# A change to a kernel

A Trainium2 kernel in raw Bass. Each change is traced through the code before it is run; then its result is given, and at the end why.

## The inputs

From the reference program:

~~~python
kernel_name = 'mk_perceiver_d2_seqx_r2_d7f2dc'
~~~

The reference program's inputs, by name, type and shape:

~~~text
x: float32 [1, 512, 512]
ctx_1024: float32 [1, 8192, 512]
mask_S2_ik0: int32 [8192]
L0_xattn_qkv_w: float32 [1536, 512]
L0_xattn_proj_w: float32 [512, 512]
L0_xattn_proj_b: float32 [512]
L0_attn_sin: float32 [2048, 32]
L0_attn_cos: float32 [2048, 32]
L0_attn_decay: float32 [16, 2, 1]
L0_attn_Wq: float32 [512, 512]
L0_attn_Wv: float32 [512, 512]
L0_attn_Wo: float32 [512, 512]
L0_attn_Wg: float32 [512, 512]
L0_attn_ln_g: float32 [512]
L0_attn_ln_b: float32 [512]
L0_ffn_w_gate: float32 [1536, 512]
L0_ffn_w_up: float32 [1536, 512]
L0_ffn_w_down: float32 [512, 1536]
L1_xattn_Wq: float32 [512, 512]
L1_xattn_Wkv: float32 [64, 512]
L1_xattn_Wc: float32 [512, 512]
L1_attn_W_in: float32 [2320, 512]
L1_attn_conv_w: float32 [1280, 4]
L1_attn_conv_b: float32 [1280]
L1_attn_dt_bias: float32 [16]
L1_attn_A_log: float32 [16]
L1_attn_D: float32 [16]
L1_attn_norm_w: float32 [1024]
L1_attn_W_out: float32 [512, 1024]
L1_ffn_w1: float32 [2048, 512]
L1_ffn_conv_w: float32 [2048, 1, 3]
L1_ffn_conv_b: float32 [2048]
L1_ffn_w2: float32 [512, 2048]
~~~

## The kernel

This version passes the check below. Parts that the changes do not touch are left out, as marked.

~~~python
from contextlib import ExitStack
import concourse.bass as bass
from concourse import mybir
F32 = mybir.dt.float32
F16 = mybir.dt.float16
BF16 = mybir.dt.bfloat16
I32 = mybir.dt.int32
U32 = mybir.dt.uint32
ALU = mybir.AluOpType
ACT = mybir.ActivationFunctionType
AX = mybir.AxisListType
RMAX = bass.bass_isa.ReduceOp.max
RADD = bass.bass_isa.ReduceOp.add
P = 128
D = 512
DT = D // P
N = 512
NT = N // P
M = 8192
MT = M // P
CH = 4
NCH = MT // CH
PAIRS = NCH // 2
EPS = 1e-5
ROUND = 12582912.0
FF0 = 1536
F0T = FF0 // P
QB = 32
ATT_H = 16
DH = D // ATT_H
SSM_H = 16
SSM_P = 64
SSM_I = SSM_H * SSM_P
SSM_N = 128
CONV = SSM_I + 2 * SSM_N
CVT = CONV // P
IT = SSM_I // P
PROJ = 2 * SSM_I + 2 * SSM_N + SSM_H
FF1 = 2048
F1T = FF1 // P
NEG = -1e30
Q_SCALE = float(D // 8) ** -0.5
def layout(v, np):
    def arr(name):
        return np.asarray(v[name])
    def blocks32(w):
        o, i = w.shape
        return w.reshape(o // QB, QB, i // P, P // QB, QB).transpose(3, 1, 2, 0, 4).reshape(P, (i // P) * o)
    def columns(x):
        return x.reshape(-1, P).T
    ctx = arr("ctx_1024")[0]
    qkv = arr("L0_xattn_qkv_w")
    wkv = arr("L1_xattn_Wkv")
    w_in = arr("L1_attn_W_in")
    out = {
# ... lines 56 to 65 left out
        "ffnB": np.concatenate([blocks32(arr("L0_ffn_w_" + n)).reshape(P, 4, FF0) for n in ("gate", "up", "down")],
                               axis=1).transpose(1, 0, 2),
        "Wq1T": arr("L1_xattn_Wq").T,
        "Wk1T": np.tile(wkv[:DH].T, (1, P // DH)), "Wv1T": wkv[DH:].T,
        "Wc1T": arr("L1_xattn_Wc").T,
        "WinT": w_in.T,
        "convw": arr("L1_attn_conv_w").reshape(CVT, P, 4).transpose(1, 0, 2), "convb": columns(arr("L1_attn_conv_b")),
# ... lines 73 to 80 left out
def perceiver_kernel(nc, a, out, stages=6):
    ctx = ExitStack()
    with ctx:
        def sb(name, shape, dt):
            return ctx.enter_context(nc.sbuf_tensor(name, shape, dt))
        def sem(name):
            return ctx.enter_context(nc.semaphore(name))
        X = sb("X", [P, NT, D], F32)
        XN = sb("XN", [P, NT, D], F32)
        XT = sb("XT", [P, DT, N], F32)
        IDENT = sb("IDENT", [P, P], F32)
        ONES = sb("ONES", [P, P], F32)
        MEANW = sb("MEANW", [P, P], F32)
        UPPER = sb("UPPER", [P, P], F32)
        IDENTB = sb("IDENTB", [P, P], BF16)
        FUTUREB = sb("FUTUREB", [P, P], BF16)
        ZROW = sb("ZROW", [1, D], F16)
        MASKI = sb("MASKI", [P, MT], I32)
        MASK = sb("MASK", [P, MT], F32)
        W_RECIP = sb("W_RECIP", [P, 8], F32)
        W_MEAN = sb("W_MEAN", [P, 2], F32)
        MASKC = sb("MASKC", [P, 2, CH], F32)
        EPSC = sb("EPSC", [P, 1], F32)
        STATS = sb("STATS", [P, NT, 6], F32)
        MV = sb("MV", [P, NT, 2], F32)
        STD = sb("STD", [P, NT], F32)
        RSTD = sb("RSTD", [P, NT], F32)
        COLS = sb("COLS", [P, 64], F32)
        SM = sb("SM", [P, 64], F32)
        arena = sb("arena", [P, 178 * 256], F32)
        PS = ctx.enter_context(nc.psum_tensor("PS", [P, 8, 512], F32))
        def view(at, shape, dt=F32):
            size = 2 if dt in (F16, BF16) else 4
            n = 1
            for s in shape:
                n *= s
            v = arena[:, at // 4:(at + n * size) // 4]
            if dt != F32:
                v = v.bitcast(dt)
            if len(shape) == 1:
                return v
            if len(shape) == 2:
                return v.rearrange("p (a b) -> p a b", a=shape[0])
            return v.rearrange("p (a b c) -> p a b c", a=shape[0], b=shape[1])
        K = 1024
        def marks(*names):
            return {name: n + 1 for n, name in enumerate(names)}
        PE_MARK = marks("s0_close", "s0_den", "s1_mean", "s1_var", "s4_dt_psum", "s5_row_psum", "s5_col_psum")
        DVE_MARK = marks("s0_mask", "s1_rstd", "w_scale", "s3_memidx", "s4_dtb", "s4_dta", "s5_xinv", "s5_row", "s5_amb2")
        ACT_MARK = marks("s1_std", "s4_softplus", "s4_rms")
        POOL_MARK = marks("s0_primed", "const_ready", "s1_wall", "s3_primed", "s3_iota", "s4_pad", "s5_pad", "s5_amb")
        pe_marks = sem("pe_marks")
        dve_marks = sem("dve_marks")
# ... lines 134 to 150 left out
        dve_order = sem("dve_order")
# ... lines 152 to 154 left out
        def settle(eng):
            eng.sem_inc(settled, 1)
        def norm_tile(dve, stage, t):
            n = NT * stage + t + 1
            dve.bn_stats(STATS[:, t, :], X[:, t, :]).then_inc(ln_stats, 1)
            dve.wait_ge(ln_stats, n)
            dve.bn_aggr(MV[:, t, :], STATS[:, t, :]).then_inc(ln_var, 1)
            dve.wait_ge(ln_std, n)
            dve.reciprocal(RSTD[:, t:t + 1], STD[:, t:t + 1]).then_inc(ln_rstd, 1)
            dve.wait_ge(ln_rstd, n)
            return dve.tensor_scalar(XN[:, t, :], X[:, t, :], MV[:, t, 0:1], RSTD[:, t:t + 1],
                                     ALU.subtract, ALU.mult)
        def norm_act(act, stage):
            for t in range(NT):
                act.wait_ge(ln_var, NT * stage + t + 1)
                act.activation(STD[:, t:t + 1], MV[:, t, 1:2], ACT.Sqrt, bias=EPSC[:, 0:1]).then_inc(ln_std, 1)
        def add_tile(dve, stage, t):
            dve.wait_ge(out_psum, NT * stage + t + 1)
            dve.tensor_tensor(X[:, t, :], PS[:, 4 + t, :], X[:, t, :], ALU.add).then_inc(x_done, 1)
            dve.wait_ge(x_done, NT * stage + t + 1)
        def turn_tile(pe, stage, t):
            pe.wait_ge(ln_xn, NT * stage + t + 1)
            for c in range(DT):
                ins = pe.transpose(PS[:, c, t * P:(t + 1) * P], XN[:, t, c * P:(c + 1) * P], IDENT[:, :])
                if t == NT - 1:
                    ins.then_inc(xt_psum, 1)
        def transpose_x_act(act, stage):
            for c in range(DT):
                act.wait_ge(xt_psum, DT * stage + c + 1)
                act.copy(XT[:, c, :], PS[:, c, :]).then_inc(xt_ready, 1)
        class Order:
            def __init__(self, eng, s):
                self.eng, self.s, self.n = eng, s, 0
            def add(self, n):
                self.n += n
            def __call__(self, ins):
                self.n += 1
                ins.then_inc(self.s, 1)
                self.eng.wait_ge(self.s, self.n)
            def note(self, ins):
                self.n += 1
                ins.then_inc(self.s, 1)
            def wait(self):
                self.eng.wait_ge(self.s, self.n)
        ST = view(0, [MT, N])
        CR = view(128 * K, [2, CH, 512])
        CHI = view(144 * K, [2, CH, 512], F16)
        CLO = view(152 * K, [2, CH, 512], F16)
        QHI = view(160 * K, [DT, N], F16)
        QLO = view(164 * K, [DT, N], F16)
        PHI = view(160 * K, [CH, N], F16)
        PLO = view(172 * K, [CH, N], F16)
        PSUMS = view(164 * K, [N])
        RUNMAX = view(168 * K, [N])
        COLMAX = view(170 * K, [N])
        WQ = view(0, [DT, D])
        WK = view(8 * K, [DT, D])
        WQK = view(16 * K, [DT, D])
        PROJT = XN
        WVT = XT
        O = view(0, [NT, D])
        Z = view(8 * K, [DT, D])
        BIAS = view(16 * K, [D])
# ... lines 218 to 244 left out
        BANKS = 8
        AHEAD_SPLIT = 2
        AHEAD_TILES = CH + 1
        AHEAD_BANK = BANKS
# ... lines 249 to 475 left out
        RW = view(18 * K, [4, DT, D])
        STATE = view(50 * K, [DT, N])
        SQ = STATE
        Y = view(58 * K, [DT, N])
        GATE = view(66 * K, [DT, N])
        RSTDB = view(74 * K, [N])
        WABS = view(0, [2, 2048])
        LAM, LNG, LNB = SM[:, 0:DT], SM[:, DT:2 * DT], SM[:, 2 * DT:3 * DT]
# ... lines 484 to 491 left out
        def s1_loads(sp):
            for n, name in enumerate(("WvT", "WqT", "WgT", "WoT")):
                sp.dma_start(RW[:, n], a[name].rearrange("(t p) c -> p t c", p=P)).then_inc(w_in[1], 16)
            for dst, name in ((LAM, "lam"), (LNG, "lng"), (LNB, "lnb")):
                sp.dma_start(dst, a[name]).then_inc(w_in[1], 16)
        def s1_pool(pool, link):
            scale_pieces(pool, 0, 10)
            pool.wait_ge(s1_abs, 8)
            pool.partition_all_reduce(COLS[:, 56:64], COLS[:, 48:56], P, RADD).then_inc(pool_marks, 1)
# ... lines 501 to 524 left out
        def s1_dve(dve, link):
# ... lines 526 to 544 left out
            for e in range(DT):
                link(dve.scalar_tensor_tensor(out=Y[:, e, :], in0=Y[:, e, :], scalar=LNG[:, e:e + 1], in1=RSTDB,
                                              op0=ALU.mult, op1=ALU.mult))
                dve.scalar_tensor_tensor(out=Y[:, e, :], in0=Y[:, e, :], scalar=LNB[:, e:e + 1], in1=GATE[:, e, :],
                                         op0=ALU.add, op1=ALU.mult).then_inc(s1_mod, 1)
            requantise(dve, link, 9)
            dve.wait_ge(pool_marks, POOL_MARK["s1_wall"])
            link(dve.tensor_reduce(W_MEAN[:, :], COLS[:, 56:64].rearrange("p (w n) -> p w n", w=2), AX.X, ALU.add))
            link(dve.tensor_scalar(W_MEAN[:, :], W_MEAN[:, :], 1.0 / (FF1 * D), 1e-5, ALU.mult, ALU.max))
            dve.reciprocal(W_RECIP[:, :].rearrange("p (w n) -> p w n", w=2),
                           W_MEAN[:, :].unsqueeze(2).to_broadcast([P, 2, 4])).then_inc(dve_marks, 1)
            for t in range(NT):
                add_tile(dve, 1, t)
                link(norm_tile(dve, 2, t))
                dve.tensor_reduce(TILE_MAG[:, 0, t:t + 1], XN[:, t, :], AX.X, ALU.max,
                                  apply_absolute_value=True).then_inc(s2_tmag, 1)
        def s1_pe(pe):
            pe.wait_ge(w_in[1], 7 * 16)
# ... lines 563 to 575 left out
            for e in range(DT):
                ins = pe.matmul(PS[:, 4, :], MEANW[:, :], Y[:, e, :], start=(e == 0), stop=(e == DT - 1))
            ins.then_inc(pe_marks, 1)
            for e in range(DT):
                pe.wait_ge(s1_sq, e + 1)
                ins = pe.matmul(PS[:, 5, :], MEANW[:, :], SQ[:, e, :], start=(e == 0), stop=(e == DT - 1))
            ins.then_inc(pe_marks, 1)
            pe.wait_ge(s1_mod, DT)
            for t in range(NT):
# ... lines 585 to 588 left out
        UP = view(0, [F0T, N])
        GT = view(24 * K, [F0T, N])
        SG = view(48 * K, [F0T, N])
        PIECE = FF0
        PIECES = 3 * F0T * D // PIECE
        FRAW = view(76 * K, [4, PIECE])
        NBLK = PIECE // QB
        BSC = view(100 * K, [PIECES, NBLK])
        BRC = view(102 * K + 512, [PIECES, NBLK])
        FW = view(106 * K, [3, F0T * D])
        FWP = view(106 * K, [PIECES, PIECE])
        GTW = FW[:, 0].rearrange("p (t o) -> p t o", t=DT)
        UPW = FW[:, 1].rearrange("p (t o) -> p t o", t=DT)
        DNW = FW[:, 2].rearrange("p (t o) -> p t o", t=F0T)
        TILE_MAG = view(105 * K, [2, F0T])
        SLICES = 3
        PER = F0T // SLICES
        AM = COLS[:, 8:13]
        AR = COLS[:, 16:21]
        SC = COLS[:, 24:29]
        RC = COLS[:, 32:37]
# ... lines 610 to 630 left out
        def s2_loads(sp):
            for p in range(PIECES):
                if p >= 4:
                    sp.wait_ge(s2_w, p - 3)
                sp.dma_start(FRAW[:, p % 4, :], a["ffnB"][p]).then_inc(s2_raw[p % 4], 16)
# ... lines 636 to 650 left out
        def scale_pieces(pool, start, end):
            for p in range(start, end):
                w = FRAW[:, p % 4, :].rearrange("p (k s) -> p k s", s=QB)
                pool.wait_ge(s2_brc, p + 1)
                pool.tensor_tensor(w, w, BRC[:, p, :].unsqueeze(2).to_broadcast([P, NBLK, QB]),
                                   ALU.mult).then_inc(s2_scaled, 1)
        def add_round(act, p):
            act.wait_ge(s2_scaled, p + 1)
            act.activation(FRAW[:, p % 4, :], FRAW[:, p % 4, :], ACT.Copy, bias=ROUND).then_inc(s2_rounded, 1)
        def tiles(v, k):
            return v[:, k * PER:(k + 1) * PER, :]
        def s2_pool(pool, link):
            for n in range(4):
                if n == 1:
                    scale_pieces(pool, 10, PIECES)
                pool.wait_ge(s2_mag, n + 1)
                pool.partition_all_reduce(AR[:, n:n + 1], AM[:, n:n + 1], P, RMAX).then_inc(s2_all, 1)
            pool.wait_ge(s2_scale, 4)
            for k in range(SLICES):
                link(pool.tensor_scalar(tiles(UP, k), tiles(UP, k), RC[:, 3:4], ROUND, ALU.mult, ALU.add))
                pool.tensor_scalar(tiles(UP, k), tiles(UP, k), -ROUND, SC[:, 3:4], ALU.add, ALU.mult).then_inc(s2_up_q, 1)
            pool.wait_ge(s2_mag, 5)
            pool.partition_all_reduce(AR[:, 4:5], AM[:, 4:5], P, RMAX).then_inc(s2_all, 1)
        def take_up(act, start, end):
            for g in range(start, end):
                act.wait_ge(s2_up_psum, g + 1)
                act.copy(UP[:, g, :], PS[:, (F0T + g) % 8, :]).then_inc(s2_up, 1)
# ... lines 678 to 704 left out
        def s2_dve(dve, link):
            def scale_of(n, last=None):
                dve.wait_ge(s2_all, n + 1)
                if last is not None:
                    link(dve.tensor_scalar(AR[:, n:n + 1], AR[:, n:n + 1], SC[:, last:last + 1], None, ALU.mult))
                link(dve.tensor_scalar(SC[:, n:n + 1], AR[:, n:n + 1], 1.0 / 32767.0, 1e-12, ALU.mult, ALU.max))
                if last is None:
                    dve.reciprocal(RC[:, n:n + 1], SC[:, n:n + 1]).then_inc(s2_scale, 1)
                else:
                    link(dve.reciprocal(RC[:, n:n + 1], SC[:, n:n + 1]))
                    dve.tensor_scalar(RC[:, n:n + 1], RC[:, n:n + 1], SC[:, last:last + 1], None,
                                      ALU.mult).then_inc(s2_scale, 1)
                dve.wait_ge(s2_scale, n + 1)
# ... lines 718 to 723 left out
            def tile_magnitude(n, v, g, copied):
                dve.wait_ge(copied, g + 1)
                dve.tensor_reduce(TILE_MAG[:, n, g:g + 1], v[:, g, :], AX.X, ALU.max,
                                  apply_absolute_value=True).then_inc(s2_tmag, 1)
# ... lines 728 to 750 left out
            dve.wait_ge(s2_tmag, NT + F0T + 8 + SLICES)
            dve.tensor_reduce(AM[:, 2:3], TILE_MAG[:, 0, 0:SLICES], AX.X, ALU.max).then_inc(s2_mag, 1)
            scale_of(2)
            for g in range(8, F0T):
                tile_magnitude(1, UP, g, s2_up)
            dve.wait_ge(s2_tmag, NT + 2 * F0T + SLICES)
            dve.tensor_reduce(AM[:, 3:4], TILE_MAG[:, 1, :], AX.X, ALU.max).then_inc(s2_mag, 1)
            scale_of(3)
            for k in range(SLICES):
# ... lines 760 to 763 left out
                dve.tensor_reduce(TILE_MAG[:, 1, k:k + 1], tiles(GT, k), AX.XY, ALU.max,
                                  apply_absolute_value=True).then_inc(s2_tmag, 1)
            dve.wait_ge(s2_tmag, NT + 2 * F0T + 2 * SLICES)
            dve.tensor_reduce(AM[:, 4:5], TILE_MAG[:, 1, 0:SLICES], AX.X, ALU.max).then_inc(s2_mag, 1)
            scale_of(4, last=2)
            for k in range(SLICES):
# ... lines 770 to 775 left out
        def s2_pe(pe):
            for t in range(NT):
                turn_tile(pe, 2, t)
            for n, (w, psum) in enumerate(((GTW, s2_gt_psum), (UPW, s2_up_psum))):
                pe.wait_ge(s2_w, 4 * n + 4)
                for g in range(F0T):
                    at = n * F0T + g
                    if at >= 8:
                        if at - 8 < F0T:
                            pe.wait_ge(s2_gt, at - 7)
                        else:
                            pe.wait_ge(s2_up, at - 7 - F0T)
                    for c in range(DT):
                        if at == 0:
# ... lines 790 to 803 left out
        W12B = view(53 * K, [8, 2048], BF16)
        WQ1 = view(86 * K, [DT, D])
        WK1 = view(94 * K, [DT, P])
        WV1 = view(96 * K, [DT, DH])
        WC1 = view(97 * K, [DT, D])
        CR3 = view(106 * K, [2, CH, 512])
        CHI3 = view(122 * K, [2, CH, 512], F16)
        CLO3 = view(130 * K, [2, CH, 512], F16)
        QHI3 = view(138 * K, [DT, N], F16)
        QLO3 = view(142 * K, [DT, N], F16)
        QS = view(146 * K, [DT, N])
        TRAW = view(154 * K, [2048])
        TMID = view(162 * K, [2048])
        TOP8 = view(170 * K, [2, NT, 8])
        IDX8 = view(171 * K, [2, NT, 8], U32)
        TOPV = view(172 * K, [NCH, NT])
        TOPI = view(172 * K + 512, [NCH, NT])
        FROM_END = view(173 * K, [NCH, NT], I32)
        FROM_ENDF = view(173 * K + 512, [NCH, NT])
        BEST = view(174 * K, [NT])
        MEMIDX = view(174 * K + 64, [NT], U32)
        NMAX = view(174 * K + 512, [NT * ATT_H])
        RS3 = view(175 * K, [NT * ATT_H])
        MEM = view(106 * K, [NT, D])
        MEMT = view(114 * K, [DT, N])
        MKT = view(122 * K, [N])
        MVAL = view(124 * K, [NT, DH])
        PB = view(126 * K, [6, N])
        ATTT = view(138 * K, [DT, N])
        PTB = view(154 * K, [2, NT, N])
        UNITS = NT * ATT_H
        LAG = 4
# ... lines 836 to 853 left out
        s3_kv = sem("s3_kv")
# ... lines 855 to 918 left out
            def turn(u):
                h, t = u // NT, u % NT
                act.wait_ge(s3_pt_psum, u + 1)
                if h >= 2:
                    act.wait_ge(s3_pv, h - 1)
                act.copy(PTB[:, h % 2, :, t * P:(t + 1) * P],
                         PS[:, 4 + u % 2, :].rearrange("p (m l) -> p m l", m=NT)).then_inc(s3_pt[1], 1)
# ... lines 926 to 941 left out
        def s3_dve(dve, link):
# ... lines 943 to 945 left out
            with dve.Fori(0, PAIRS) as i:
# ... lines 947 to 961 left out
                dve.wait_ge(s3_clip, i + 2)
                dve.tensor_scalar(TMID, TMID, -1.0, ROUND, ALU.max, ALU.add).then_inc(s3_whole, 1)
                dve.wait_ge(s3_whole, i + 1)
                dve.tensor_scalar(W12B[:, i, :], TMID, ROUND, None, ALU.subtract).then_inc(s3_tern, 1)
# ... lines 966 to 971 left out
            link(dve.tensor_reduce(BEST, TOPI.rearrange("p c t -> p t c"), AX.X, ALU.max))
            dve.tensor_scalar(MEMIDX, BEST, -1.0, float(M), ALU.mult, ALU.add).then_inc(dve_marks, 1)
            dve.wait_ge(s3_kv_psum, 2)
            dve.tensor_copy(MKT, PS[:, 4, :]).then_inc(s3_kv, 1)
            dve.tensor_copy(MVAL.rearrange("p a b -> p (a b)"), PS[:, 5, 0:NT * DH]).then_inc(s3_kv, 1)
            def turn(u):
                h, t = u // NT, u % NT
                dve.wait_ge(s3_pt_psum, u + 1)
                if h >= 2:
                    dve.wait_ge(s3_pv, h - 1)
                dve.tensor_copy(PTB[:, h % 2, :, t * P:(t + 1) * P],
                                PS[:, 4 + u % 2, :].rearrange("p (m l) -> p m l", m=NT)).then_inc(s3_pt[0], 1)
            for u in range(UNITS + LAG):
                if u < UNITS:
                    dve.wait_ge(s3_logits, u + 1)
                    dve.tensor_reduce(NMAX[:, u:u + 1], PS[:, u % 4, :], AX.X, ALU.max,
                                      negate=True).then_inc(s3_nmax, 1)
                if 1 <= u <= UNITS:
                    dve.wait_ge(s3_p, u)
# ... lines 991 to 996 left out
        def s3_pe(pe):
# ... lines 998 to 1031 left out
            ins.then_inc(s3_kv_psum, 1)
            for t in range(NT):
                for c in range(DT):
                    ins = pe.matmul(PS[:, 5, t * DH:(t + 1) * DH], MEMT[:, c, t * P:(t + 1) * P], WV1[:, c, :],
                                    start=(c == 0), stop=(c == DT - 1))
            ins.then_inc(s3_kv_psum, 1)
            pe.wait_ge(s3_kv, 2)
            def logits(u):
                h, t = u // NT, u % NT
                rows = slice(DH * (h % 4), DH * (h % 4) + DH)
                if u >= 4:
                    pe.wait_ge(s3_p, u - 3)
                pe.matmul(PS[:, u % 4, :], QS[rows, h // 4, t * P:(t + 1) * P], MKT[rows, :],
                          start=True, stop=True).then_inc(s3_logits, 1)
            def turn(u):
                pe.wait_ge(s3_pn, u + 1)
                if u >= 2:
                    pe.wait_ge(s3_pt[u % 2], u // 2)
                for m in range(NT):
                    ins = pe.transpose(PS[:, 4 + u % 2, m * P:(m + 1) * P], PB[:, u % 6, m * P:(m + 1) * P],
                                       IDENT[:, :])
                ins.then_inc(s3_pt_psum, 1)
            def weigh(h):
                pe.wait_ge(s3_pt[0], 2 * h + 2)
                pe.wait_ge(s3_pt[1], 2 * h + 2)
                if h >= 8:
                    pe.wait_ge(s3_attt, h // 4 - 1)
                for m in range(NT):
                    ins = pe.matmul(PS[DH * (h % 4):DH * (h % 4) + DH, 6 + (h // 4) % 2, :], MVAL[:, m, :],
                                    PTB[:, h % 2, m, :], start=(m == 0), stop=(m == NT - 1))
                ins.then_inc(s3_pv, 1)
# ... lines 1063 to 1078 left out
        WIN = view(0, [DT, PROJ])
        WOUT = view(37 * K, [IT, D])
        XBC = view(85 * K, [CVT, N + 3])
        CV = view(106 * K, [CVT, N])
        ZG = view(127 * K, [NT, SSM_I])
        YS = view(143 * K, [NT, SSM_I])
        DTX = view(85 * K, [SSM_I])
        WDTX = view(89 * K, [SSM_I])
        DECAY = view(93 * K, [SSM_H, P])
        BNAT = view(163 * K, [P])
        HS = view(101 * K, [SSM_I])
        TMP = view(159 * K, [SSM_I])
        YT = view(106 * K, [IT, N])
        SMALL = 164 * K
        CONVW = view(SMALL, [CVT, 4])
        CONVB = view(SMALL + 256, [CVT])
        DTB = view(SMALL + 512, [SSM_H])
        ALOG = view(SMALL + 768, [SSM_H])
        SSMD = view(SMALL + 1024, [SSM_H])
        NORMW = view(SMALL + 1280, [IT])
        DTV = view(SMALL + 1536, [NT, SSM_H])
        DTA = view(SMALL + 1792, [NT, SSM_H])
        DTE = view(SMALL + 2048, [NT, SSM_H])
        LA = view(SMALL + 2304, [3, SSM_H])
        ELA = view(SMALL + 2560, [3, SSM_H])
        NLA = view(SMALL + 2816, [SSM_H])
        MS = view(SMALL + 3072, [NT])
        RMS = view(SMALL + 3328, [NT])
# ... lines 1107 to 1124 left out
        s4_hs = sem("s4_hs")
# ... lines 1126 to 1129 left out
        s4_yt = sem("s4_yt")
        def heads(v, n=SSM_H):
            return v.rearrange("p (h c) -> p h c", h=n)
        def s4_loads(sp):
            sp.dma_start(WIN, a["WinT"].rearrange("(t p) c -> p t c", p=P)).then_inc(w_in[4], 16)
            sp.dma_start(WOUT, a["WoutT"].rearrange("(t p) c -> p t c", p=P)).then_inc(w_in[4], 16)
        def s4_sp(sp):
            sp.wait_ge(x_done, NT * 4)
            for dst, name in ((CONVW, "convw"), (CONVB, "convb"), (NORMW, "normw")):
                sp.dma_start(dst, a[name]).then_inc(small_in, 16)
            for dst, name in ((DTB, "dtb"), (ALOG, "alog"), (SSMD, "ssmd")):
                sp.dma_start(dst, a[name].partition_broadcast(P)).then_inc(small_in, 16)
        def s4_pool(pool, link):
            pool.wait_ge(x_done, NT * 4)
            pool.memset(XBC[:, :, 0:3], 0.0).then_inc(pool_marks, 1)
        def s4_act(act, link):
            transpose_x_act(act, 4)
            act.wait_ge(dve_marks, DVE_MARK["s4_dtb"])
            link(act.activation(DTE, DTV, ACT.Abs))
            link(act.activation(DTE, DTE, ACT.Exp, scale=-1.0))
# ... lines 1150 to 1152 left out
            for g in range(CVT + 2):
# ... lines 1154 to 1156 left out
                if g >= 2:
                    act.wait_ge(s4_conv, g - 1)
                    act.activation(CV[:, g - 2, :], CV[:, g - 2, :], ACT.Silu).then_inc(s4_cv, 1)
            for g in range(2 * NT):
                act.wait_ge(s4_z_psum, g + 1)
                act.activation(ZG[:, g // 2, (g % 2) * 512:(g % 2 + 1) * 512], PS[:, 4 + g % 2, :],
                               ACT.Silu).then_inc(s4_z, 1)
            for q in range(NT):
                act.wait_ge(s4_la, q + 1)
                act.activation(ELA, LA, ACT.Exp).then_inc(s4_ela, 1)
                if q:
                    act.wait_ge(s4_intra, q)
# ... lines 1169 to 1174 left out
            for q in range(NT):
                act.wait_ge(s4_ys, q + 1)
                act.activation(ZG[:, q, :], YS[:, q, :], ACT.Square, accum_out=MS[:, q:q + 1]).then_inc(s4_ms, 1)
                act.wait_ge(s4_ms, q + 1)
            act.activation(RMS, MS, ACT.Sqrt, scale=1.0 / SSM_I, bias=EPSC[:, 0:1]).then_inc(act_marks, 1)
            for c in range(IT):
                act.wait_ge(s4_yt_psum, c + 1)
# ... lines 1182 to 1185 left out
        def s4_dve(dve, link):
            dve.wait_ge(small_in, 6 * 16)
            dve.wait_ge(pe_marks, PE_MARK["s4_dt_psum"])
            dve.tensor_tensor(DTV, PS[:, 6, 0:NT * SSM_H].rearrange("p (t h) -> p t h", t=NT),
                              DTB.unsqueeze(1).to_broadcast([P, NT, SSM_H]), ALU.add).then_inc(dve_marks, 1)
            dve.wait_ge(act_marks, ACT_MARK["s4_softplus"])
            link(dve.scalar_tensor_tensor(out=DTV, in0=DTV, scalar=0.0, in1=DTE, op0=ALU.max, op1=ALU.add))
            link(dve.tensor_scalar(ALOG, ALOG, -1.0, None, ALU.mult))
            dve.tensor_tensor(DTA, DTV, ALOG.unsqueeze(1).to_broadcast([P, NT, SSM_H]), ALU.mult).then_inc(dve_marks, 1)
            dve.wait_ge(pool_marks, POOL_MARK["s4_pad"])
            for g in range(CVT):
# ... lines 1197 to 1204 left out
                    else:
                        ins.then_inc(s4_conv, 1)
            dve.wait_ge(s4_conv, CVT)
            dve.memset(HS, 0.0).then_inc(s4_hs, 1)
            for q in range(NT):
                dve.wait_ge(s4_small, q + 1)
                if q:
                    dve.wait_ge(s4_decay, 4 * q)
                link(dve.tensor_copy(LA[:, 0, :], PS[:, 2, P:P + SSM_H]))
                link(dve.tensor_copy(LA[:, 2, :], PS[:, 2, P + SSM_H:P + 2 * SSM_H]))
                link(dve.tensor_scalar(NLA, LA[:, 0, :], -1.0, None, ALU.mult))
                dve.tensor_tensor(LA[:, 1, :], LA[:, 2, :], LA[:, 0, :], ALU.subtract).then_inc(s4_la, 1)
                link(dve.tensor_copy(BNAT, PS[:, 2, 0:P]))
                xs = PS[:, 0:2, :].rearrange("p a (h c) -> p (a h) c", c=SSM_P)
                link(dve.tensor_tensor(heads(DTX), xs, DTV[:, q, :].unsqueeze(2).to_broadcast([P, SSM_H, SSM_P]),
                                       ALU.mult))
                dve.tensor_tensor(heads(YS[:, q, :]), xs, SSMD.unsqueeze(2).to_broadcast([P, SSM_H, SSM_P]),
                                  ALU.mult).then_inc(s4_read, 1)
                dve.wait_ge(s4_ela, q + 1)
                dve.tensor_tensor(heads(WDTX), heads(DTX), ELA[:, 1, :].unsqueeze(2).to_broadcast([P, SSM_H, SSM_P]),
                                  ALU.mult).then_inc(s4_wdtx, 1)
                for g in range(4):
                    dve.wait_ge(s4_decay, 4 * q + g + 1)
                    dve.tensor_tensor(DECAY[:, 4 * g:4 * g + 4, :], DECAY[:, 4 * g:4 * g + 4, :],
                                      PS[:, 3, 0:P].unsqueeze(1).to_broadcast([P, 4, P]), ALU.mult).then_inc(s4_mix, 1)
                dve.wait_ge(s4_read, q + 1)
                dve.wait_ge(s4_intra, q + 1)
                link(dve.tensor_tensor(YS[:, q, :], PS[:, 0:2, :].rearrange("p a b -> p (a b)"), YS[:, q, :], ALU.add))
                if q:
                    dve.wait_ge(s4_inter, q)
                    link(dve.tensor_tensor(heads(TMP), PS[:, 4:6, :].rearrange("p a (h c) -> p (a h) c", c=SSM_P),
                                           ELA[:, 0, :].unsqueeze(2).to_broadcast([P, SSM_H, SSM_P]), ALU.mult))
                    link(dve.tensor_tensor(YS[:, q, :], YS[:, q, :], TMP, ALU.add))
                dve.wait_ge(s4_z, 2 * q + 2)
                dve.tensor_tensor(YS[:, q, :], YS[:, q, :], ZG[:, q, :], ALU.mult).then_inc(s4_ys, 1)
                dve.wait_ge(s4_hs, q + 1)
                link(dve.tensor_tensor(heads(HS), heads(HS), ELA[:, 2, :].unsqueeze(2).to_broadcast([P, SSM_H, SSM_P]),
                                       ALU.mult))
                dve.wait_ge(s4_state, q + 1)
                dve.tensor_tensor(HS, HS, PS[:, 6:8, :].rearrange("p a b -> p (a b)"), ALU.add).then_inc(s4_hs, 1)
            dve.wait_ge(act_marks, ACT_MARK["s4_rms"])
            link(dve.reciprocal(RMS, RMS))
            for q in range(NT):
                dve.tensor_scalar(YS[:, q, :], YS[:, q, :], RMS[:, q:q + 1], None, ALU.mult).then_inc(s4_yn, 1)
            for t in range(NT):
                add_tile(dve, 4, t)
                quantise_row_tile(dve, link, t)
        def s4_pe(pe):
            pe.wait_ge(w_in[4], 2 * 16)
            for t in range(NT):
                for c in range(DT):
                    if t == 0:
                        pe.wait_ge(xt_ready, DT * 4 + c + 1)
                    ins = pe.matmul(PS[:, 6, t * SSM_H:(t + 1) * SSM_H], XT[:, c, t * P:(t + 1) * P],
                                    WIN[:, c, PROJ - SSM_H:PROJ], start=(c == 0), stop=(c == DT - 1))
            ins.then_inc(pe_marks, 1)
            for g in range(CVT):
                if g >= 4:
# ... lines 1263 to 1267 left out
            for g in range(2 * NT):
# ... lines 1269 to 1273 left out
                                    WIN[:, c, half * 512:(half + 1) * 512], start=(c == 0), stop=(c == DT - 1))
                ins.then_inc(s4_z_psum, 1)
            pe.wait_ge(dve_marks, DVE_MARK["s4_dta"])
            pe.wait_ge(s4_cv, CVT)
            pe.wait_ge(s4_z, 2 * NT)
            for q in range(NT):
                cols = slice(q * P, (q + 1) * P)
                if q:
                    pe.wait_ge(s4_ys, q)
                    pe.wait_ge(s4_hs, q + 1)
                for c in range(IT):
                    pe.transpose(PS[:, c // 4, (c % 4) * P:(c % 4 + 1) * P], CV[:, c, cols], IDENT[:, :])
                pe.transpose(PS[:, 2, 0:P], CV[:, IT, cols], IDENT[:, :])
                pe.matmul(PS[:, 2, P:P + SSM_H], UPPER[:, :], DTA[:, q, :], start=True, stop=True)
                pe.matmul(PS[:, 2, P + SSM_H:P + 2 * SSM_H], ONES[:, :], DTA[:, q, :], start=True, stop=True)
                pe.matmul(PS[:, 3, 0:P], CV[:, IT, cols], CV[:, IT + 1, cols], start=True, stop=True).then_inc(s4_small, 1)
                for g in range(4):
                    for h in range(4):
                        at = PS[:, 4 + g, h * P:(h + 1) * P]
                        pe.matmul(at, IDENTB[:, :], FUTUREB[:, :], start=True, stop=False)
# ... lines 1294 to 1296 left out
                pe.wait_ge(s4_read, q + 1)
                for h in range(SSM_H):
                    pe.wait_ge(s4_mix, 4 * q + h // 4 + 1)
                    ins = pe.matmul(PS[:, h // 8, (h % 8) * SSM_P:(h % 8 + 1) * SSM_P], DECAY[:, h, :],
                                    DTX[:, h * SSM_P:(h + 1) * SSM_P], start=True, stop=True)
                ins.then_inc(s4_intra, 1)
                if q:
                    for half in range(2):
                        ins = pe.matmul(PS[:, 4 + half, :], CV[:, IT + 1, cols], HS[:, half * 512:(half + 1) * 512],
                                        start=True, stop=True)
                    ins.then_inc(s4_inter, 1)
                pe.wait_ge(s4_wdtx, q + 1)
                for half in range(2):
                    ins = pe.matmul(PS[:, 6 + half, :], BNAT, WDTX[:, half * 512:(half + 1) * 512], start=True, stop=True)
                ins.then_inc(s4_state, 1)
            pe.wait_ge(s4_yn, NT)
            pe.wait_ge(s4_hs, NT + 1)
            for c in range(IT):
                if c >= 4:
# ... lines 1316 to 1318 left out
                ins.then_inc(s4_yt_psum, 1)
            pe.wait_ge(s4_yt, IT)
            for t in range(NT):
                for c in range(IT):
# ... lines 1323 to 1330 left out
        XQT = view(85 * K, [DT, N], BF16)
        HT = view(89 * K, [F1T, N + 2])
        CO = view(122 * K, [F1T, N])
        HQ = view(154 * K, [F1T, N], BF16)
        ROWSC = view(170 * K, [N])
        AMX = view(172 * K, [N])
        AMB = view(174 * K, [N])
        HSC = view(176 * K, [N])
        FCW = view(0, [F1T, 3])
        FCB = view(1 * K, [F1T])
        HABS = view(2 * K, [2, N])
        XCL = COLS[:, 0:4]
        XSC = COLS[:, 4:8]
        XINV = COLS[:, 8:12]
        OSC = COLS[:, 20:24]
# ... lines 1346 to 1352 left out
        def s5_sp(sp):
            sp.wait_ge(x_done, NT * 5)
            sp.dma_start(FCW, a["fconvw"]).then_inc(w_in[5], 16)
            sp.dma_start(FCB, a["fconvb"]).then_inc(w_in[5], 16)
        def s5_pool(pool, link):
            pool.wait_ge(x_done, NT * 5)
            pool.memset(HT[:, :, 0:1], 0.0)
            pool.memset(HT[:, :, N + 1:N + 2], 0.0).then_inc(pool_marks, 1)
            pool.wait_ge(s5_mag, F1T + 1)
            pool.partition_all_reduce(AMB, AMX, P, RMAX).then_inc(pool_marks, 1)
        def s5_act(act, link):
            for c in range(DT):
                act.wait_ge(xt_psum, DT * 5 + c + 1)
                act.copy(XQT[:, c, :], PS[:, c, :]).then_inc(xt_ready, 1)
            for g in range(F1T):
                act.wait_ge(s5_conv, g + 1)
                act.activation(CO[:, g, :], CO[:, g, :], ACT.Silu).then_inc(s5_silu, 1)
                act.wait_ge(s5_silu, g + 1)
                if g >= 2:
                    act.wait_ge(s5_mag, g)
                act.activation(HABS[:, g % 2, :], CO[:, g, :], ACT.Abs).then_inc(s5_habs, 1)
        def quantise_row_tile(dve, link, t):
            link(norm_tile(dve, 5, t))
            link(dve.tensor_reduce(XCL[:, t:t + 1], XN[:, t, :], AX.X, ALU.max, apply_absolute_value=True))
            link(dve.tensor_scalar(XCL[:, t:t + 1], XCL[:, t:t + 1], 1e-5, None, ALU.max))
            link(dve.reciprocal(XSC[:, t:t + 1], XCL[:, t:t + 1]))
            link(dve.tensor_scalar(XSC[:, t:t + 1], XSC[:, t:t + 1], 127.0, None, ALU.mult))
            link(dve.tensor_scalar(XN[:, t, :], XN[:, t, :], XSC[:, t:t + 1], ROUND, ALU.mult, ALU.add))
            dve.tensor_scalar(XN[:, t, :], XN[:, t, :], ROUND, None, ALU.subtract).then_inc(ln_xn, 1)
# ... lines 1382 to 1389 left out
            def magnitude(g):
                dve.wait_ge(s5_habs, g + 1)
                dve.wait_ge(s5_mag, g + 1)
                dve.tensor_tensor(AMX, HABS[:, g % 2, :], AMX, ALU.max).then_inc(s5_mag, 1)
# ... lines 1394 to 1446 left out
        SP_PARTS = [s0_sp, (lambda *a: None), (lambda *a: None), s3_sp, s4_sp, s5_sp]
        POOL_PARTS = [s0_pool, s1_pool, s2_pool, s3_pool, s4_pool, s5_pool]
        ACT_PARTS = [s0_act, s1_act, s2_act, s3_act, s4_act, s5_act]
        DVE_PARTS = [s0_dve, s1_dve, s2_dve, s3_dve, s4_dve, s5_dve]
        PE_PARTS = [s0_pe, s1_pe, s2_pe, s3_pe, s4_pe, s5_pe]
# ... lines 1452 to 1454 left out
        def _(sp):
            sp.dma_start(X[:, :, :], a["x"].rearrange("(t p) c -> p t c", p=P)).then_inc(x_in, 16)
            for part in SP_PARTS[:stages]:
                part(sp)
            sp.wait_ge(x_done, NT * stages)
            sp.dma_start(out.rearrange("(t p) c -> p t c", p=P), X[:, :, :]).then_inc(out_done, 16)
            sp.wait_ge(out_done, 16)
        @block.gpsimd
        def _(pool):
            link = Order(pool, pool_order)
            setup_pool(pool, link)
            for part in POOL_PARTS[:stages]:
                part(pool, link)
        @block.scalar
        def _(act):
            link = Order(act, act_order)
            act.wait_ge(pool_marks, POOL_MARK["const_ready"])
            for part in ACT_PARTS[:stages]:
                part(act, link)
        @block.vector
        def _(dve):
            link = Order(dve, dve_order)
            dve.wait_ge(x_in, 16)
            dve.wait_ge(pool_marks, POOL_MARK["const_ready"])
            for part in DVE_PARTS[:stages]:
                part(dve, link)
        @block.tensor
        def _(pe):
            pe.wait_ge(pool_marks, POOL_MARK["const_ready"])
            for part in PE_PARTS[:stages]:
                part(pe)
def kernel(**inputs):
# ... lines 1487 to 1492 left out
    for name, value in layout(inputs, np).items():
        value = np.ascontiguousarray(value)
        arrays[f"in_{name}"] = value
        aps[name] = nc.dram_tensor(f"in_{name}", value.shape, mb.dt.from_np(value.dtype), kind="ExternalInput").ap()
    out = nc.dram_tensor("out_latents", (N, D), F32, kind="ExternalOutput").ap()
# ... lines 1498 to 1501 left out
~~~

## The check

Each version is built for the chip and then run in the instruction-level simulator with its race detector on. The run must end, and the outputs must be finite and agree with the reference within bounds. A version can fail by a data race, a semaphore race, a deadlock, NaN or inf, wrong values, a read of memory that it has not written, or a refusal by the build. The simulator fills memory that was never written with NaN and refuses most reads of bytes that still belong to an earlier tile.

## Change 1, to the kernel above

~~~diff
--- before.py
+++ after.py
@@ -66,7 +66,7 @@
         "ffnB": np.concatenate([blocks32(arr("L0_ffn_w_" + n)).reshape(P, 4, FF0) for n in ("gate", "up", "down")],
                                axis=1).transpose(1, 0, 2),
         "Wq1T": arr("L1_xattn_Wq").T,
-        "Wk1T": np.tile(wkv[:DH].T, (1, P // DH)), "Wv1T": wkv[DH:].T,
+        "Wk1T": np.tile(wkv[:DH].T, (1, P // DH)), "Wv1T": np.tile(wkv[DH:].T, (1, P // DH)),
         "Wc1T": arr("L1_xattn_Wc").T,
         "WinT": w_in.T,
         "convw": arr("L1_attn_conv_w").reshape(CVT, P, 4).transpose(1, 0, 2), "convb": columns(arr("L1_attn_conv_b")),
@@ -125,7 +125,7 @@
         K = 1024
         def marks(*names):
             return {name: n + 1 for n, name in enumerate(names)}
-        PE_MARK = marks("s0_close", "s0_den", "s1_mean", "s1_var", "s4_dt_psum", "s5_row_psum", "s5_col_psum")
+        PE_MARK = marks("s0_close", "s0_den", "s1_mean", "s1_var", "s4_dt_psum", "s4_sums", "s5_row_psum", "s5_col_psum")
         DVE_MARK = marks("s0_mask", "s1_rstd", "w_scale", "s3_memidx", "s4_dtb", "s4_dta", "s5_xinv", "s5_row", "s5_amb2")
         ACT_MARK = marks("s1_std", "s4_softplus", "s4_rms")
         POOL_MARK = marks("s0_primed", "const_ready", "s1_wall", "s3_primed", "s3_iota", "s4_pad", "s5_pad", "s5_amb")
@@ -600,7 +600,7 @@
         GTW = FW[:, 0].rearrange("p (t o) -> p t o", t=DT)
         UPW = FW[:, 1].rearrange("p (t o) -> p t o", t=DT)
         DNW = FW[:, 2].rearrange("p (t o) -> p t o", t=F0T)
-        TILE_MAG = view(105 * K, [2, F0T])
+        TILE_MAG = SM[:, 40:64].rearrange("p (a b) -> p a b", a=2)
         SLICES = 3
         PER = F0T // SLICES
         AM = COLS[:, 8:13]
@@ -804,8 +804,8 @@
         W12B = view(53 * K, [8, 2048], BF16)
         WQ1 = view(86 * K, [DT, D])
         WK1 = view(94 * K, [DT, P])
-        WV1 = view(96 * K, [DT, DH])
-        WC1 = view(97 * K, [DT, D])
+        WV1 = view(96 * K, [DT, P])
+        WC1 = view(98 * K, [DT, D])
         CR3 = view(106 * K, [2, CH, 512])
         CHI3 = view(122 * K, [2, CH, 512], F16)
         CLO3 = view(130 * K, [2, CH, 512], F16)
@@ -973,7 +973,7 @@
             dve.tensor_scalar(MEMIDX, BEST, -1.0, float(M), ALU.mult, ALU.add).then_inc(dve_marks, 1)
             dve.wait_ge(s3_kv_psum, 2)
             dve.tensor_copy(MKT, PS[:, 4, :]).then_inc(s3_kv, 1)
-            dve.tensor_copy(MVAL.rearrange("p a b -> p (a b)"), PS[:, 5, 0:NT * DH]).then_inc(s3_kv, 1)
+            dve.tensor_copy(MVAL, PS[:, 5, :].rearrange("p (a b) -> p a b", a=NT)[:, :, 0:DH]).then_inc(s3_kv, 1)
             def turn(u):
                 h, t = u // NT, u % NT
                 dve.wait_ge(s3_pt_psum, u + 1)
@@ -1032,7 +1032,7 @@
             ins.then_inc(s3_kv_psum, 1)
             for t in range(NT):
                 for c in range(DT):
-                    ins = pe.matmul(PS[:, 5, t * DH:(t + 1) * DH], MEMT[:, c, t * P:(t + 1) * P], WV1[:, c, :],
+                    ins = pe.matmul(PS[:, 5, t * P:(t + 1) * P], MEMT[:, c, t * P:(t + 1) * P], WV1[:, c, :],
                                     start=(c == 0), stop=(c == DT - 1))
             ins.then_inc(s3_kv_psum, 1)
             pe.wait_ge(s3_kv, 2)
@@ -1082,11 +1082,11 @@
         CV = view(106 * K, [CVT, N])
         ZG = view(127 * K, [NT, SSM_I])
         YS = view(143 * K, [NT, SSM_I])
-        DTX = view(85 * K, [SSM_I])
-        WDTX = view(89 * K, [SSM_I])
-        DECAY = view(93 * K, [SSM_H, P])
+        DTX = view(85 * K, [SSM_I + SSM_P])
+        WDTX = view(90 * K, [SSM_I])
+        DECAY = view(94 * K, [SSM_H, P])
         BNAT = view(163 * K, [P])
-        HS = view(101 * K, [SSM_I])
+        HS = view(102 * K, [SSM_I])
         TMP = view(159 * K, [SSM_I])
         YT = view(106 * K, [IT, N])
         SMALL = 164 * K
@@ -1098,6 +1098,8 @@
         NORMW = view(SMALL + 1280, [IT])
         DTV = view(SMALL + 1536, [NT, SSM_H])
         DTA = view(SMALL + 1792, [NT, SSM_H])
+        DTVA = view(SMALL + 1536, [2 * NT, SSM_H])
+        SUMS = view(SMALL + 3584, [2, NT, SSM_H])
         DTE = view(SMALL + 2048, [NT, SSM_H])
         LA = view(SMALL + 2304, [3, SSM_H])
         ELA = view(SMALL + 2560, [3, SSM_H])
@@ -1186,7 +1188,7 @@
         def s4_dve(dve, link):
             dve.wait_ge(small_in, 6 * 16)
             dve.wait_ge(pe_marks, PE_MARK["s4_dt_psum"])
-            dve.tensor_tensor(DTV, PS[:, 6, 0:NT * SSM_H].rearrange("p (t h) -> p t h", t=NT),
+            dve.tensor_tensor(DTV, PS[:, 6, :].rearrange("p (t c) -> p t c", t=NT)[:, :, P - SSM_H:],
                               DTB.unsqueeze(1).to_broadcast([P, NT, SSM_H]), ALU.add).then_inc(dve_marks, 1)
             dve.wait_ge(act_marks, ACT_MARK["s4_softplus"])
             link(dve.scalar_tensor_tensor(out=DTV, in0=DTV, scalar=0.0, in1=DTE, op0=ALU.max, op1=ALU.add))
@@ -1205,23 +1207,26 @@
                     else:
                         ins.then_inc(s4_conv, 1)
             dve.wait_ge(s4_conv, CVT)
+            link(dve.memset(DTX[:, SSM_I:], 0.0))
             dve.memset(HS, 0.0).then_inc(s4_hs, 1)
+            dve.wait_ge(pe_marks, PE_MARK["s4_sums"])
+            link(dve.tensor_copy(SUMS, PS[:, 6, 0:2 * P].rearrange("p (k t h) -> p k t h", k=2, t=2 * NT)[:, :, NT:, :]))
             for q in range(NT):
                 dve.wait_ge(s4_small, q + 1)
                 if q:
                     dve.wait_ge(s4_decay, 4 * q)
-                link(dve.tensor_copy(LA[:, 0, :], PS[:, 2, P:P + SSM_H]))
-                link(dve.tensor_copy(LA[:, 2, :], PS[:, 2, P + SSM_H:P + 2 * SSM_H]))
+                link(dve.tensor_copy(LA[:, 0, :], SUMS[:, 0, q, :]))
+                link(dve.tensor_copy(LA[:, 2, :], SUMS[:, 1, q, :]))
                 link(dve.tensor_scalar(NLA, LA[:, 0, :], -1.0, None, ALU.mult))
                 dve.tensor_tensor(LA[:, 1, :], LA[:, 2, :], LA[:, 0, :], ALU.subtract).then_inc(s4_la, 1)
                 link(dve.tensor_copy(BNAT, PS[:, 2, 0:P]))
                 xs = PS[:, 0:2, :].rearrange("p a (h c) -> p (a h) c", c=SSM_P)
-                link(dve.tensor_tensor(heads(DTX), xs, DTV[:, q, :].unsqueeze(2).to_broadcast([P, SSM_H, SSM_P]),
+                link(dve.tensor_tensor(heads(DTX[:, 0:SSM_I]), xs, DTV[:, q, :].unsqueeze(2).to_broadcast([P, SSM_H, SSM_P]),
                                        ALU.mult))
                 dve.tensor_tensor(heads(YS[:, q, :]), xs, SSMD.unsqueeze(2).to_broadcast([P, SSM_H, SSM_P]),
                                   ALU.mult).then_inc(s4_read, 1)
                 dve.wait_ge(s4_ela, q + 1)
-                dve.tensor_tensor(heads(WDTX), heads(DTX), ELA[:, 1, :].unsqueeze(2).to_broadcast([P, SSM_H, SSM_P]),
+                dve.tensor_tensor(heads(WDTX), heads(DTX[:, 0:SSM_I]), ELA[:, 1, :].unsqueeze(2).to_broadcast([P, SSM_H, SSM_P]),
                                   ALU.mult).then_inc(s4_wdtx, 1)
                 for g in range(4):
                     dve.wait_ge(s4_decay, 4 * q + g + 1)
@@ -1229,10 +1234,11 @@
                                       PS[:, 3, 0:P].unsqueeze(1).to_broadcast([P, 4, P]), ALU.mult).then_inc(s4_mix, 1)
                 dve.wait_ge(s4_read, q + 1)
                 dve.wait_ge(s4_intra, q + 1)
-                link(dve.tensor_tensor(YS[:, q, :], PS[:, 0:2, :].rearrange("p a b -> p (a b)"), YS[:, q, :], ALU.add))
+                link(dve.tensor_tensor(heads(YS[:, q, :]), PS[:, 4:8, :].rearrange("p a (h c) -> p (a h) c", c=P)[:, :, 0:SSM_P],
+                                       heads(YS[:, q, :]), ALU.add))
                 if q:
                     dve.wait_ge(s4_inter, q)
-                    link(dve.tensor_tensor(heads(TMP), PS[:, 4:6, :].rearrange("p a (h c) -> p (a h) c", c=SSM_P),
+                    link(dve.tensor_tensor(heads(TMP), PS[:, 0:2, :].rearrange("p a (h c) -> p (a h) c", c=SSM_P),
                                            ELA[:, 0, :].unsqueeze(2).to_broadcast([P, SSM_H, SSM_P]), ALU.mult))
                     link(dve.tensor_tensor(YS[:, q, :], YS[:, q, :], TMP, ALU.add))
                 dve.wait_ge(s4_z, 2 * q + 2)
@@ -1241,7 +1247,7 @@
                 link(dve.tensor_tensor(heads(HS), heads(HS), ELA[:, 2, :].unsqueeze(2).to_broadcast([P, SSM_H, SSM_P]),
                                        ALU.mult))
                 dve.wait_ge(s4_state, q + 1)
-                dve.tensor_tensor(HS, HS, PS[:, 6:8, :].rearrange("p a b -> p (a b)"), ALU.add).then_inc(s4_hs, 1)
+                dve.tensor_tensor(HS, HS, PS[:, 2:4, :].rearrange("p a b -> p (a b)"), ALU.add).then_inc(s4_hs, 1)
             dve.wait_ge(act_marks, ACT_MARK["s4_rms"])
             link(dve.reciprocal(RMS, RMS))
             for q in range(NT):
@@ -1255,8 +1261,8 @@
                 for c in range(DT):
                     if t == 0:
                         pe.wait_ge(xt_ready, DT * 4 + c + 1)
-                    ins = pe.matmul(PS[:, 6, t * SSM_H:(t + 1) * SSM_H], XT[:, c, t * P:(t + 1) * P],
-                                    WIN[:, c, PROJ - SSM_H:PROJ], start=(c == 0), stop=(c == DT - 1))
+                    ins = pe.matmul(PS[:, 6, t * P:(t + 1) * P], XT[:, c, t * P:(t + 1) * P],
+                                    WIN[:, c, PROJ - P:PROJ], start=(c == 0), stop=(c == DT - 1))
             ins.then_inc(pe_marks, 1)
             for g in range(CVT):
                 if g >= 4:
@@ -1274,6 +1280,10 @@
                                     WIN[:, c, half * 512:(half + 1) * 512], start=(c == 0), stop=(c == DT - 1))
                 ins.then_inc(s4_z_psum, 1)
             pe.wait_ge(dve_marks, DVE_MARK["s4_dta"])
+            for k, rows in enumerate((UPPER, ONES)):
+                ins = pe.matmul(PS[:, 6, k * P:(k + 1) * P], rows[:, :], DTVA.rearrange("p t h -> p (t h)"),
+                                start=True, stop=True)
+            ins.then_inc(pe_marks, 1)
             pe.wait_ge(s4_cv, CVT)
             pe.wait_ge(s4_z, 2 * NT)
             for q in range(NT):
@@ -1284,8 +1294,6 @@
                 for c in range(IT):
                     pe.transpose(PS[:, c // 4, (c % 4) * P:(c % 4 + 1) * P], CV[:, c, cols], IDENT[:, :])
                 pe.transpose(PS[:, 2, 0:P], CV[:, IT, cols], IDENT[:, :])
-                pe.matmul(PS[:, 2, P:P + SSM_H], UPPER[:, :], DTA[:, q, :], start=True, stop=True)
-                pe.matmul(PS[:, 2, P + SSM_H:P + 2 * SSM_H], ONES[:, :], DTA[:, q, :], start=True, stop=True)
                 pe.matmul(PS[:, 3, 0:P], CV[:, IT, cols], CV[:, IT + 1, cols], start=True, stop=True).then_inc(s4_small, 1)
                 for g in range(4):
                     for h in range(4):
@@ -1297,17 +1305,17 @@
                 pe.wait_ge(s4_read, q + 1)
                 for h in range(SSM_H):
                     pe.wait_ge(s4_mix, 4 * q + h // 4 + 1)
-                    ins = pe.matmul(PS[:, h // 8, (h % 8) * SSM_P:(h % 8 + 1) * SSM_P], DECAY[:, h, :],
-                                    DTX[:, h * SSM_P:(h + 1) * SSM_P], start=True, stop=True)
+                    ins = pe.matmul(PS[:, 4 + h // 4, (h % 4) * P:(h % 4 + 1) * P], DECAY[:, h, :],
+                                    DTX[:, h * SSM_P:h * SSM_P + P], start=True, stop=True)
                 ins.then_inc(s4_intra, 1)
                 if q:
                     for half in range(2):
-                        ins = pe.matmul(PS[:, 4 + half, :], CV[:, IT + 1, cols], HS[:, half * 512:(half + 1) * 512],
+                        ins = pe.matmul(PS[:, half, :], CV[:, IT + 1, cols], HS[:, half * 512:(half + 1) * 512],
                                         start=True, stop=True)
                     ins.then_inc(s4_inter, 1)
                 pe.wait_ge(s4_wdtx, q + 1)
                 for half in range(2):
-                    ins = pe.matmul(PS[:, 6 + half, :], BNAT, WDTX[:, half * 512:(half + 1) * 512], start=True, stop=True)
+                    ins = pe.matmul(PS[:, 2 + half, :], BNAT, WDTX[:, half * 512:(half + 1) * 512], start=True, stop=True)
                 ins.then_inc(s4_state, 1)
             pe.wait_ge(s4_yn, NT)
             pe.wait_ge(s4_hs, NT + 1)
~~~

### Trace

1. Hunks in order.
- `Wv1T` is tiled to 128 columns.
- `PE_MARK` gains `s4_sums` (6) after `s4_dt_psum` (5). The s5 marks become 7 and 8.
- `TILE_MAG` moves from 105K to `SM[:, 40:64]`.
- `WV1` is `[DT, P]` at 96K, and `WC1` moves to 98K.
- The `MVAL` copy reads bank 5 at stride 128, and the value matmul writes 128 columns per t.
- `DTX` has 1088 elements. `WDTX`, `DECAY` and `HS` move up 1K.
- `DTVA` and `SUMS` are new views.
- The dt projection writes all 512 columns of bank 6, and DVE reads the last 16 of each 128.
- DVE zeroes the `DTX` tail, waits for `s4_sums` and copies bank 6 into `SUMS`. `LA` now comes from `SUMS`.
- PE writes two sum matmuls to bank 6, and the per-q sums in bank 2 go.
- Intra output moves to banks 4-7, inter to banks 0-1, state to banks 2-3.

2. Do the s3 weights fit? `WV1` takes 4*128*4 = 2048 bytes, 96K..98K. `WC1` takes 8K, 98K..106K, and `CR3` starts at 106K. `TILE_MAG` at 105K would have met `WC1`, and it is no longer there. Its 24 columns are `SM` 40..63, while `LAM`, `LNG` and `LNB` end at 12. Other uses of `SM` may be in left-out lines. The load instructions for these weights are left out too.

3. Is the value path right? For t=3 the output is bank 5, columns 384..511, from the four c products. The first 32 columns are the original weight, because the tile repeats it. The copy takes `[P,4,128][:, :, 0:32]` into `MVAL` `[P,4,32]`. Each `start=True` clears flags over the whole bank, but the earlier t group is already complete and data is kept. This closes, with `s3_kv_psum` at 2 before the copy.

4. Arena in s4. `DTX` is 4352 bytes, 85K..89.25K. `WDTX` is 90K..94K, `DECAY` 94K..102K, `HS` 102K..106K, `CV` from 106K. `XBC` is 10*515*4 = 20600 bytes from 85K, ending near 105.1K, so the tail memset and the `HS` memset overlap it. Both follow `dve.wait_ge(s4_conv, CVT)`, as the convolution readers have finished by then. `DTV` is at SMALL+1536 for 256 bytes and `DTA` at +1792 for 256, so `DTVA` covers exactly both. `SUMS` is +3584..+4096, past `RMS` at +3328. Views in the left-out lines after `RMS` cannot be judged.

5. Is the dt projection indexed right? `PROJ` = 2320, and the weight slice is 2192..2319. Its last 16 columns are the old 2304..2319. DVE reads `P - SSM_H:` = 112..127 of each t. This matches.

6. Are the sums right? The moving operand has 128 columns: t 0..3 are `DTV`, 4..7 are `DTA`. For k=0 the output is columns 0..127 from `UPPER`, for k=1 columns 128..255 from `ONES`. `[:, :, NT:, :]` keeps the `DTA` half, giving `[P,2,4,16]`. `LA[:,0]` takes k=0 and `LA[:,2]` takes k=1, as before. PE waits `s4_dta`, set after the linked final `DTV` write, so both halves are written. That wait also follows the DVE read of dt in bank 6. The second `start=True` clears flags only, not data.

7. Does h=15 read past the operand? It reads `DTX` 960..1087. The last 64 are zeroed by the linked memset, and PE waits `s4_read` >= 1, incremented later by DVE. For h=0 the extra 64 columns are head 1, finite. Output columns 64..127 of each block are ignored by `[:, :, 0:SSM_P]`. Closed.

8. Intra in banks 4-7. At q=0, h=0..3 write bank 4 after `s4_mix` >= 1. The DVE mix for group g waits `s4_decay` 4q+g+1; the ACT lines that set it are left out, but `DECAY` is what DVE multiplies, so ACT's read of bank 4+g precedes it. At q=1 PE waits `s4_ys` >= 1, after the linked DVE add from `PS[:, 4:8, :]`. At q=3 it waits `s4_ys` >= 3. This is ordered.

9. Inter in banks 0-1. The write follows `s4_read` q+1, after the xs reads. The DVE read into `TMP` follows `s4_inter` q, and the next transposes wait `s4_ys`. State in banks 2-3: `BNAT` is copied before `s4_read`, and the last mix read of bank 3 is `s4_mix` 4q+4, waited at h=12. The next q waits `s4_hs` q+1, which is 2 at q=1: memset plus the q=0 add. Ordered.

10. Who protects the new bank 6 read? DVE runs `link(dve.tensor_copy(SUMS, PS[:, 6, 0:2 * P]...))` once, after `pe_marks` >= 6. PE, after incrementing `pe_marks`, waits `s4_cv` >= 10 and `s4_z` >= 8, then enters q=0. The `if q:` waits are skipped. It transposes into banks 0-2, writes bank 3, then in the g loop writes `PS[:, 4 + g, ...]`. At g=2, h=0 the matmul `pe.matmul(at, IDENTB[:, :], FUTUREB[:, :], start=True, stop=False)` writes bank 6, columns 0..127, which hold the k=0 sums.

11. Does any wait carry the completion of the copy to PE? `s4_cv` comes from ACT after `s4_conv` up to 10, which DVE raises before the memsets and before the copy. `s4_z` comes from ACT after `s4_z_psum`, a PE semaphore. `s4_dta` is earlier still. `s4_hs` reaches 1 before the copy and is not waited at q=0. `s4_la` comes after the copy, yet the printed PE waits before g=2 do not name it; the first PE wait that follows the copy is `s4_read` >= 1, after the g loop. Before the change these sums were in bank 2, and bank 6 was last read for dt before `s4_dtb`, so PE's `s4_dta` wait covered it.

12. Can the left-out lines close this? Three lines follow the FUTUREB matmul inside the loops. They must at least finish the accumulation (`stop=False`) and signal ACT. No diff line adds a wait there, and nothing printed shows one on a DVE event later than the copy. On timing, ACT's eight Silu passes make the copy likely to finish first, so the values would usually be right. That is luck of timing, not an order. The Trainium skill states that engines run independently, and that a TensorE write with a VectorE access in one bank and quadrant must be kept apart with semaphores.

13. Deadlock: DVE waits for `s4_sums`, and PE's sum matmuls need only `s4_dta`, `z` and conv progress, which come from DVE work before that wait. No cycle.

14. Weighing: addressing, values and the other bank moves close. The unordered pair is the DVE `SUMS` copy from bank 6 against PE's q=0, g=2 decay matmul. The forecast is a data race reported in stage 4, unless a left-out PE line holds a wait.

Verdict before the run: it fails with a data race (chance of passing: 20 in 100).

### Result

The version failed with a data race.

~~~text
PsumBankConflict: PSUM bank conflict (core 0): PE WRITE(PS) and the earlier DVE READ(PS) both use PSUM bank 6, partitions 0-31, and nothing orders them: the earlier instruction is DVE instruction #943 and engine PE is only synchronized with DVE instructions through #940.
Prior Instruction I-3213 : DVE TensorCopy wait:S[pe_marks]>=6 out=[dt.float32@arena_set+42880:[[45568, 128], [1, 128]]] in=[dt.float32@PS_set+3136:[[4096, 128], [128, 2], [1, 64]]]  update:S[dve_order]++1
Current Instruction I-5456 :  PE Matmult out=[dt.float32@PS_set+3072:[[4096, 128], [1, 128]]] in=[dt.bfloat16@FUTUREB_set:[[128, 128], [1, 128]], dt.bfloat16@IDENTB_set:[[128, 128], [1, 128]]] start_tensor_calc=True stop_tensor_calc=False tile_size=(128, 128) tile_position=(0, 0) 
~~~

## Trying a fix

Steps 10 and 11 found this: DVE #943 is the `SUMS` copy from bank 6, I-5456 is PE's `FUTUREB` matmul at q=0, g=2, and PE is synchronized only through #940. PE needs a wait that covers the copy; `s4_hs`, raised after it and awaited at q=0, supplies one.

~~~diff
--- before.py
+++ after.py
@@ -1209,7 +1209,7 @@
             dve.wait_ge(s4_conv, CVT)
             link(dve.memset(DTX[:, SSM_I:], 0.0))
-            dve.memset(HS, 0.0).then_inc(s4_hs, 1)
             dve.wait_ge(pe_marks, PE_MARK["s4_sums"])
             link(dve.tensor_copy(SUMS, PS[:, 6, 0:2 * P].rearrange("p (k t h) -> p k t h", k=2, t=2 * NT)[:, :, NT:, :]))
+            dve.memset(HS, 0.0).then_inc(s4_hs, 1)
             for q in range(NT):
                 dve.wait_ge(s4_small, q + 1)
@@ -1291,5 +1291,5 @@
                 if q:
                     pe.wait_ge(s4_ys, q)
-                    pe.wait_ge(s4_hs, q + 1)
+                pe.wait_ge(s4_hs, q + 1)
                 for c in range(IT):
                     pe.transpose(PS[:, c // 4, (c % 4) * P:(c % 4 + 1) * P], CV[:, c, cols], IDENT[:, :])
~~~

`link` makes DVE wait for the copy before the `HS` memset raises `s4_hs` to 1, and PE now awaits that before any q=0 write. The counts stay the same: q=1 still needs 2. No cycle arises, because PE raises `s4_sums` before the new wait and DVE needs nothing later from PE for the memset. What remains is a fault hidden behind the first, chiefly `SM` or `SUMS` meeting a view in left-out lines; a pass is more likely. Chance of passing: 86 in 100.

The patched version passed the check.

The pass confirms that `s4_hs` >= 1, raised after the linked `SUMS` copy and awaited at q=0, carries the missing order; the patched version was not run on a chip. This cures the fault and keeps the whole change. It adds more order than g=2 needs: at q=0 the transposes, the bank 3 matmul and the first two decay groups can no longer overlap the copy or the `HS` memset.

## Why change 1 failed

The deciding rule is in the Trainium skill's PSUM page: two engines that use one bank and quadrant need a semaphore between them. Before the change the sums sat in bank 2, and bank 6's earlier read, the dt add, preceded the `s4_dta` mark that PE awaits.

A run on a chip could go wrong too: an overlap raises `PSUM_COLLISION` and can corrupt the read, and an early matmul would replace sums.

The trace in hindsight. Steps 10 and 11 decided it: the bank 6 write at g=2, h=0, then each PE wait tested against the `SUMS` copy.

Step 13 is false in "which come from DVE work before that wait": z progress is PE's `s4_z_psum` and ACT's `s4_z`. Its finding of no cycle stands, as the patched version ends.

Step 12's "ACT's eight Silu passes make the copy likely to finish first" is a timing guess; all eight z matmul groups precede the sums on PE, so some Silus may already be done.

Steps 8, 11 and 12 leaned on left-out PE and ACT lines. The message settles that no hidden wait before h=0 of g=2 covers the copy. The patched version's pass supports the other bank moves in the simulator.

To carry over. When a change parks a new result in a PSUM bank that another engine drains, find the next access to that bank and quadrant by any engine other than the draining one, first loop trip included, and name the wait, or chain of waits, that carries the drain's completion. Waits guarded by `if q:` give nothing at q=0.
